# A change to a kernel

A Trainium2 kernel in raw Bass. Each change is traced through the code before it is run; then its result is given, and at the end why.

## The inputs

From the reference program:

~~~python
kernel_name = 'mk_gnn_ffn_d4_gnn_r32_be2b57'
~~~

The reference program's inputs, by name, type and shape:

~~~text
x: float32 [625, 768]
src: int32 [20000]
dst: int32 [20000]
L0_gnn_W1s: float32 [768, 768]
L0_gnn_b1s: float32 [768]
L0_gnn_W1d: float32 [768, 768]
L0_gnn_b1d: float32 [768]
L0_gnn_attn1: float32 [8, 96]
L0_gnn_ln1_w: float32 [768]
L0_gnn_ln1_b: float32 [768]
L0_gnn_Wos: float32 [768, 768]
L0_gnn_bos: float32 [768]
L0_gnn_Wod: float32 [768, 768]
L0_gnn_bod: float32 [768]
L0_gnn_attno: float32 [1, 768]
L0_gnn_lno_w: float32 [768]
L0_gnn_lno_b: float32 [768]
L0_ffn_router_w: float32 [768, 8]
L0_ffn_router_b: float32 [8]
L0_ffn_w1: float32 [8, 768, 3072]
L0_ffn_b1: float32 [8, 3072]
L0_ffn_w2: float32 [8, 3072, 768]
L0_ffn_b2: float32 [8, 768]
L1_gnn_W1: float32 [1024, 768]
L1_gnn_att_src1: float32 [8, 128]
L1_gnn_att_dst1: float32 [8, 128]
L1_gnn_b1: float32 [1024]
L1_gnn_W2: float32 [768, 1024]
L1_gnn_att_src2: float32 [1, 768]
L1_gnn_att_dst2: float32 [1, 768]
L1_gnn_b2: float32 [768]
L1_ffn_w_in: float32 [128, 768]
L1_ffn_g_in: float32 [768]
L1_ffn_w_out: float32 [768, 64]
L1_ffn_g_out: float32 [64]
L2_gnn_W: float32 [768, 768]
L2_gnn_b: float32 [768]
L2_ffn_gate_w: float32 [768, 6]
L2_ffn_gate_b: float32 [6]
L2_ffn_w1: float32 [6, 768, 96]
L2_ffn_b1: float32 [6, 96]
L2_ffn_w2: float32 [6, 96, 768]
L2_ffn_b2: float32 [6, 768]
L3_gnn_W1: float32 [768, 768]
L3_gnn_a_src1: float32 [4, 192]
L3_gnn_a_dst1: float32 [4, 192]
L3_gnn_b1: float32 [768]
L3_gnn_W2: float32 [768, 768]
L3_gnn_a_src2: float32 [4, 192]
L3_gnn_a_dst2: float32 [4, 192]
L3_gnn_b2: float32 [768]
L3_ffn_router_w: float32 [8, 768]
L3_ffn_router_b: float32 [8]
L3_ffn_expert_w: float32 [8, 768, 768]
L3_ffn_expert_b: float32 [8, 768]
~~~

## The kernel

This version passes the check below. Parts that the changes do not touch are left out, as marked.

~~~python
from contextlib import ExitStack
import numpy as np
import concourse.bass as bass
from concourse import mybir
F32 = mybir.dt.float32
BF16 = mybir.dt.bfloat16
F16 = mybir.dt.float16
F32R = mybir.dt.float32r
I32 = mybir.dt.int32
U32 = mybir.dt.uint32
ACT = mybir.ActivationFunctionType
ALU = mybir.AluOpType
AX_X = mybir.AxisListType.X
P = 128
SPLIT = 112
N = 625
R = 125
T = N // R
D = 768
# ... lines 20 to 23 left out
SLOTS = 8
# ... lines 25 to 36 left out
TU = 256
# ... lines 38 to 59 left out
HEADS = [
    dict(h=8, c=96, kind="table"),
    dict(h=1, c=768, kind="table"),
# ... lines 63 to 68 left out
LINEARS = [
# ... lines 70 to 89 left out
def units_before(n, kinds):
    return sum(T * s["h"] for s in HEADS[:n] if s["kind"] in kinds)
def build(nc, ins, out):
    ctx = ExitStack()
    with ctx:
        def sb(name, shape, dt=F32):
            return ctx.enter_context(nc.sbuf_tensor(name, shape, dt))
        def sem(name):
            return ctx.enter_context(nc.semaphore(name))
        def wait(eng, s, value):
            if isinstance(value, int) and value <= 0:
                return
            eng.wait_ge(s, value)
        logits8 = nc.dram_tensor("logits8", [N * N + SLOTS * P, 8], F32, kind="Internal").ap()
        logits1 = nc.dram_tensor("logits1", [N * N + SLOTS * P, 1], F32, kind="Internal").ap()
# ... lines 105 to 121 left out
        WB = sb("WB", [P, 2 * 6144])
        O = sb("O", [P, T, 1024])
        F = sb("F", [P, T, 1024])
        PB = sb("PB", [P, 3840])
        X = sb("X", [R, T, D])
        XN = sb("XN", [P, T, D])
# ... lines 128 to 143 left out
        rstd = sb("rstd", [R, T])
# ... lines 145 to 170 left out
        before = sb("before", [R, R])
# ... lines 172 to 183 left out
        Fz = F[:, :, :].rearrange("p t c -> p (t c)")
        Oz = O[:, :, :].rearrange("p t c -> p (t c)")
# ... lines 186 to 193 left out
        member = WB[:, 4608:4608 + (NQ * ET + 1) // 2].bitcast(BF16)[:, 0:NQ * ET].rearrange("p (b t) -> p b t", b=NQ)
        running = Fz[:, 3072:3072 + (NQ * ET + 1) // 2].bitcast(BF16)[:, 0:NQ * ET].rearrange("p (b t) -> p b t", b=NQ)
        spread = Oz[:, 0:NQ * ET].rearrange("p (b t) -> p b t", b=NQ)
        block_of = Fz[:, 2048:2048 + 2 * ET].rearrange("p (k t) -> p k t", k=2)
        bucket = Fz[:, 2370:2370 + ET]
        in_bucket, tiles_in, upto, until, lead, ends = [Fz[:, 2700 + 32 * k:2700 + 32 * k + NQ] for k in range(6)]
        tile_of, place_in, src1, dst1 = [F[:, k, GW:GW + ET] for k in range(4)]
        ohq = [(O if b < 15 else F)[:, b % 15 // 3 if b < 15 else 4, GW + 64 * (b % 3):GW + 64 * (b % 3) + 64].bitcast(F16)
               for b in range(NB)]
        ohv = [(Wz[:, D + EW * b:D + EW * (b + 1)] if b < 9 else PTz[:, EW * (b - 9):EW * (b - 8)] if b < 15
                else XTz[:, 4800:4800 + EW]).bitcast(F16) for b in range(NB)]
        block_at = Wz[:, D:D + 2 * ES].rearrange("p (k t) -> p k t", k=2)
        idT = Wz[:, 1300:1300 + 2 * P].bitcast(F16).rearrange("p (g n) -> p g n", g=2)
        oht = [O[:, k % 5, GW + 128 + 64 * (k // 5):GW + 192 + 64 * (k // 5)].bitcast(BF16) for k in (0, 1, 2, 3, 4)] \
            + [O[:, k, GW + 64 * j:GW + 64 * (j + 1)].bitcast(BF16) for k, j in ((2, 0), (2, 1), (3, 0))]
        ohs = [F[:, 1 + k % 4, GW + 64 * (k // 4):GW + 64 * (k // 4) + 64].bitcast(BF16) for k in range(8)]
        tgap = [O[:, k, GW:GW + P].bitcast(F16) for k in range(2)]
        tails = F[:, 0, GW + 152:GW + 152 + 8 * EU].rearrange("p (u h) -> p u h", u=EU)
        spread_ids = [WB[:, 1024 * b:1024 * (b + 1)].bitcast(F16) for b in range(2)]
        prod = [WB[:, 2048 + D * b:2048 + D * (b + 1)] for b in range(2)]
        ohT = [turned[0:R, b, :] for b in range(3)]
        large = [large_rows[0:R, 1 - side] for side in range(2)]
        little = [small_rows[0:R, 1 - side] for side in range(2)]
# ... lines 217 to 224 stand in the diff
        hidT = WB[0:64, 3072:3072 + N].rearrange("p (t n) -> p t n", t=T)
        uout = Fz[:, 256:256 + SU * D].rearrange("p (s d) -> p s d", s=SU)
        urows = Fz[:, 256 + SU * D:256 + 2 * SU * D].rearrange("p (s d) -> p s d", s=SU)
        hid = Fz[:, 256 + 2 * SU * D:256 + 2 * SU * D + 2 * FC * TU].rearrange("p (u n) -> p u n", u=2)
        uw1 = [XN[:, :, :].rearrange("p t d -> p (t d)")[:, G1 * u:G1 * (u + 1)] for u in range(2)]
        uw2 = [PB[:, G2 * u:G2 * (u + 1)] for u in range(2)]
        ysmall = XTz[0:P // 2, 0:D].rearrange("p (h d) -> p h d", h=2)
        picked = [PB[:, 0:T * D].rearrange("p (t d) -> p t d", t=T), O[:, :, 0:D]]
        def mask(of=None):
            return (of or NEG)[0:R, :, :].rearrange("p t n -> p (t n)")
        def par(slot, width, w=None):
            return PB[0:R, slot * width:slot * width + (w or width)]
        PS = ctx.enter_context(nc.psum_tensor("PS", [P, 8, 512], F32))
# ... lines 238 to 278 left out
        s_par = sem("params_loaded")
        s_pfree = sem("params_used")
        s_wl = [sem(f"linear_weights{u}") for u in range(2)]
        s_linp = sem("linear_in_psum")
# ... lines 283 to 304 left out
        s_lm = sem("masked_logits_ready")
# ... lines 306 to 310 left out
        s_out = sem("sums_evacuated")
# ... lines 312 to 349 left out
        s_mg = sem("hidden_ready")
        s_mb = sem("expert_in_psum")
        s_md = sem("expert_added")
        s_m2w = sem("small_experts_loaded")
# ... lines 354 to 358 left out
        s_bw = sem("bit_weights_loaded")
# ... lines 360 to 368 left out
        s_bq2 = sem("bit_hidden_rounded")
        s_bqt = sem("bit_hidden_transposed")
        s_bout = sem("bit_output_in_psum")
        s_badd = sem("bit_output_added")
        s_sec = sem("section_done")
        s_store = sem("output_stored")
        block = ctx.enter_context(nc.Block())
        PARAMS = [
            (768, ["L0_gnn_b1s", "L0_gnn_b1d", "L0_gnn_attn1", "L0_gnn_ln1_w", "L0_gnn_ln1_b"]),
            (768, ["L0_gnn_bos", "L0_gnn_bod", "L0_gnn_attno", "L0_gnn_lno_w", "L0_gnn_lno_b"]),
            (1024, ["L1_gnn_att_src1", "L1_gnn_att_dst1", "L1_gnn_b1"]),
            (768, ["L1_gnn_att_src2", "L1_gnn_att_dst2", "L1_gnn_b2"]),
            (768, ["L1_ffn_g_in", "L1_ffn_g_out"]),
            (768, ["L2_gnn_b"]),
            (768, ["L3_gnn_a_src1", "L3_gnn_a_dst1", "L3_gnn_b1"]),
            (768, ["L3_gnn_a_src2", "L3_gnn_a_dst2", "L3_gnn_b2"]),
        ]
        par_total = np.cumsum([0] + [len(p) for _, p in PARAMS]).tolist()
        LIN_W = ["L0_gnn_W1s", "L0_gnn_W1d", "L0_gnn_Wos", "L0_gnn_Wod", "L1_gnn_W1", "L1_gnn_W2",
                 "L2_gnn_W", "L3_gnn_W1", "L3_gnn_W2"]
        ROUTERS = [("L0_ffn_router_w", "L0_ffn_router_b"), ("L2_ffn_gate_w", "L2_ffn_gate_b"),
                   ("L3_ffn_router_w", "L3_ffn_router_b")]
        MIXB = ["L0_ffn_b2", "L2_ffn_b2", "L3_ffn_expert_b"]
        N_EXP = [8, 6, 8]
        @block.sync
        def _(sp):
# ... lines 395 to 404 stand in the diff
            def fill_tables():
                sp.wait_ge(s_zero, 1)
                zeros = NEG[:, :, :].rearrange("p t n -> p (t n)")
                flat8 = logits8[0:N * N].rearrange("n h -> (n h)").rearrange("(a p c) -> a p c", a=8, p=R)
                for a, b in ((0, SPLIT), (SPLIT, R)):
                    for k in range(8):
                        sp.dma_start(flat8[k, a:b], zeros[a:b]).then_inc(s_zeroed, 16)
                sp.wait_ge(s_low, 1)
                flat1 = logits1[0:N * N].rearrange("(p b) h -> p (b h)", p=R)
                for a, b in ((0, SPLIT), (SPLIT, R)):
                    sp.dma_start(flat1[a:b], C[a:b].rearrange("p t n -> p (t n)")).then_inc(s_zeroed, 16)
            def spread_targets(g):
                chunks = -(-ES // CH)
                sp.wait_ge(s_linp, 2 * T * (2 * g + 2))
                for c in range(chunks):
                    q = g * chunks + c
                    if c >= 2:
                        sp.wait_ge(s_tt, ES * g + CH * (c - 1))
                    a, b = CH * c, min(CH * (c + 1), ES)
                    sp.dma_start(spread_ids[q % 2][:, 0:(b - a) * 2 * P],
                                 node_ids[a:b].rearrange("(o t) p -> o (t p)", o=1).to_broadcast([P, (b - a) * 2 * P]))\
                      .then_inc(s_idb[q % 2], 16)
            def linear_weights(n):
                k, width, _ = LINEARS[n]
                sp.dma_start(wlin[n][:, 0:k * width], ins[LIN_W[n]]).then_inc(s_wl[n % 2], 16)
            def router(n):
                if n:
                    sp.wait_ge(s_mixp, T * n)
                    sp.wait_ge(s_comb, n)
                sp.dma_start(rw[:, :, 0:N_EXP[n]], ins[ROUTERS[n][0]]).then_inc(s_rw, 16)
                sp.dma_start(rb[:, 0:N_EXP[n]], ins[ROUTERS[n][1]].to_broadcast([R, N_EXP[n]])).then_inc(s_rw, 16)
                sp.dma_start(mixb[0:N_EXP[n], :], ins[MIXB[n]]).then_inc(s_rw, 16)
            in_two(lambda a, b: X[a:b], lambda a, b: ins["x"].rearrange("(t p) d -> p t d", p=R)[a:b], s_x)
            sp.dma_start(ident[:], ins["ident"]).then_inc(s_idx, 16)
            sp.dma_start(iota, ins["iota"]).then_inc(s_idx, 16)
            sp.dma_start(idx[:, 0:2 * ET], ins["edges"].rearrange("p t k -> p (t k)")).then_inc(s_idx, 16)
            linear_weights(0)
            for t, name in ((iota8[:], "iota8"), (iotaU[:], "iotaU"), (before[:], "before")):
# ... lines 443 to 455 stand in the diff
                    sp.dma_start(node_ids[P:ES], idT[0:ES - P, 1, :]).then_inc(s_idw, 16)
                    sp.wait_ge(s_idw, 32)
                spread_targets(g)
                if g == 0:
                    for k in range(SLOTS):
                        sp.wait_ge(s_sc[k], 16 * ((ES + SLOTS - 1 - k) // SLOTS))
                    for t in range(T):
                        if t == 1:
                            sp.wait_ge(s_whole, T)
                        if t >= 2:
                            sp.wait_ge(s_lm, 8 * (t - 1))
                        tile = logits8[0:N * N].rearrange("(t p n) h -> t p n h", t=T, p=R)[t]
                        in_two(lambda a, b: ltile[a:b, t % 2], lambda a, b: tile[a:b], s_lt[t % 2])
# ... lines 469 to 473 left out
            router(0)
# ... lines 475 to 504 left out
            first_load(0, expert)
            second_weights(0, 0, expert)
            first_load(1, expert)
            unit_loads(0)
            def units_from(u):
                with sp.If(units > u):
                    unit_loads(u)
                    if u + 1 < NU:
                        units_from(u + 1)
            units_from(1)
            sp.wait_ge(s_left, 1)
            sp.wait_ge(s_gat[T - 1], 32)
            linear_weights(4)
            linear_weights(5)
# ... lines 519 to 543 stand in the diff
                    sp.dma_start(uw3[u], expert[:, u * G3:(u + 1) * G3]).then_inc(s_m3w[u], 16)
            halves_of(0, ins["L3_ffn_expert_w"][0])
            with sp.Fori(1, 8) as e:
                halves_of(e, ins["L3_ffn_expert_w"][bass.ds(e, 1)].rearrange("o p n -> p (o n)"))
            sp.wait_ge(s_sec, 8)
            rows = out.rearrange("(t p) d -> p t d", p=R)
            in_two(lambda a, b: rows[a:b], lambda a, b: X[a:b], s_store)
            sp.wait_ge(s_store, 32)
        @block.gpsimd
        def _(pool):
            norms = [n for n in range(ROOTS) if n not in NOT_NORMS]
            def root(n, t):
                pool.wait_ge(s_mom, root_count(n, t))
                pool.tensor_tensor(rstd[:, t:t + 1], var[:, t:t + 1], mhalf[:, t:t + 1], ALU.pow).then_inc(s_root, 1)
            def rsqrt(n):
# ... lines 559 to 561 left out
                else:
                    pool.wait_ge(s_var, NOT_NORMS.index(n) + 1)
                    pool.tensor_tensor(degr[:] if n == 9 else rstd[:], degv[:] if n == 9 else var[:], mhalf[:], ALU.pow)\
# ... lines 565 to 576 left out
            def scatter(i, g):
                if i % 4 == 0:
                    pool.wait_ge(s_lg, -(-ES // 4) * g + i // 4 + 1)
                if g == 0:
                    wait(pool, s_sc[i % SLOTS], 16 * (i // SLOTS))
                    table, done = logits8, s_sc[i % SLOTS]
                else:
                    wait(pool, s_alt[i % SLOTS], 16 * (i // SLOTS))
                    table, done = logits1, s_alt[i % SLOTS]
                pool.indirect_dma_start(
                    out=table, out_offset=bass.IndirectOffsetOnAxis(ap=key[:, i:i + 1], axis=0),
# ... lines 588 to 604 left out
            blanks = [(table.rearrange("(a p b) d -> a p (b d)", a=units, p=P), a)
                      for table, units in ((slot_rows, NU + 1), (slot_outs, NU)) for a in range(units)]
# ... lines 607 to 617 left out
            for k in range(2):
                for t in range(T):
                    pool.indirect_dma_start(
                        out=slot_rows, out_offset=bass.IndirectOffsetOnAxis(ap=slots[:, k, t:t + 1], axis=0),
                        in_=XN[0:R, t, :], in_offset=None).then_inc(s_scr, 16)
# ... lines 623 to 645 left out
        def _(pe):
# ... lines 647 to 664 left out
            def blocks_of(q):
                n = min(4, ES - 4 * q)
                _, got = nc.values_load_multi_w_load_instructions(
                    idx[0:1, 8 * q:8 * q + 2 * n], engines=[mybir.EngineType.PE], min_val=0, max_val=T - 1,
                    skip_runtime_bounds_check_because="the sort gives blocks of real rows, and unfilled places block 0")
                return [(got[2 * k], got[2 * k + 1]) for k in range(n)]
            def node_rows(out, i, cd, cs, a, b, first=True):
                for side, c in ((0, cs), (1, cd)):
                    for part in (large, little):
                        mm = pe.matmul(out, ohT[i % 3][:, (1 - side) * P:(2 - side) * P],
                                       part[side][:, bass.ds(c, 1), a:b].rearrange("p o n -> p (o n)"),
                                       start=first, stop=side == 1 and part is little, skip_group_check=True)
                        first = False
                return mm
            def first_edges():
# ... lines 680 to 690 left out
                for i in range(ES):
# ... lines 692 to 701 left out
                    node_rows(zA, i, cd, cs, 512, GW, first=False).then_inc(s_za, 1)
# ... lines 703 to 734 left out
            def linear(n, between=None):
                kc, width, m = LINEARS[n]
                w = wlin[n][:, 0:kc * width].rearrange("p (k c) -> p k c", k=kc)
                hw = width // 2
                pe.wait_ge(s_wl[n % 2], 16 * (n // 2 + 1))
                for t in range(T):
                    pe.wait_ge(s_trc, 2 * T * m + 2 * t + 2)
                    for half in range(2):
# ... lines 743 to 747 left out
                        mm.then_inc(s_linp, 1)
                    if between:
                        between(t)
            def attend(n):
                h, c, kind = HEADS[n]["h"], HEADS[n]["c"], HEADS[n]["kind"]
                soft = units_before(n, ("table", "gat"))
                gat = units_before(n, ("gat",))
                every = units_before(n, ("table", "gat", "average"))
# ... lines 756 to 759 left out
                def broadcast(head):
                    wait(pe, s_v, gat + T * head)
                    for a, b in ((0, 512), (512, N)):
                        mm = pe.matmul(PSz[0:R, a:b], ident[0:h, head:head + 1].to_broadcast([h, R]),
# ... lines 764 to 777 left out
                def sum_up(s):
# ... lines 779 to 781 left out
                    wait(pe, s_out, every + s if wide else every + s - 1)
# ... lines 783 to 791 left out
                if kind == "table":
# ... lines 793 to 847 left out
            def mixture0():
# ... lines 849 to 860 left out
                def first(u, g, columns=TU):
# ... lines 862 to 900 left out
                def groups(u, columns):
                    for g in range(NG - 1):
                        first(u, g + 1, columns)
# ... lines 904 to 909 left out
                def unit(u):
# ... lines 911 to 916 left out
                    with pe.Else():
                        groups(u, TU)
                    first(u + 1, 0)
                pe.wait_ge(s_plan, 3)
                units = pe.value_load(nunits[0:1, 0:1], min_val=1, max_val=NU)
                for b in range(KD // 2):
                    turn(0, b)
                first(0, 0)
                unit(0)
                def units_from(u):
                    with pe.If(units > u):
                        unit(u)
                        if u + 1 < NU:
                            units_from(u + 1)
# ... lines 931 to 937 stand in the diff
                    for hf, (a, b) in enumerate(HALVES):
                        q = 2 * e + hf
                        wait(pe, s_mg, q - 3)
                        for k in range(KD):
                            mm = pe.matmul(PS[0:96, q % 4, 0:b - a], w1[:, e, k, :], XT[:, k, a:b],
                                           start=(k == 0), stop=(k == KD - 1))
                        mm.then_inc(s_ma, 1)
                    pe.wait_ge(s_mg, 2 * e + 2)
                    for t in range(T):
                        d = T * e + t
                        expert_out(d, t, d, [lambda t: hT[:, e % 2, t * R:(t + 1) * R]], [w2[:, e, :]])
            def mixture2():
                def two_experts(j):
                    for u in range(2):
                        pe.wait_ge(s_l3, j * 4 + 2 * u + 2)
                        for t in range(T):
                            d = u * T + t
                            wait(pe, s_md, MB3 + d + j * (2 * T) - 1)
                            for half in range(2):
                                for k in range(KD):
                                    for n, (a, b) in enumerate(((0, 0), (0, 1), (1, 0))):
# ... lines 959 to 968 left out
            def bit_layer():
                w1 = WB[:, 0:768].rearrange("p (k o) -> p k o", k=KD)
                pe.wait_ge(s_babs, 1)
                pe.matmul(PS[:, 4, 0:2], ones[:], ws[:, 0:2], start=True, stop=True).then_inc(s_bpe, 1)
                transpose_rows(5, O)
# ... lines 974 to 981 left out
                for t in range(T):
                    tr = pe.transpose(PSz[0:64, t * P:t * P + R], O[0:R, t, 0:64], ident[0:R, 0:R])
                tr.then_inc(s_bpe, 1)
                pe.wait_ge(s_bqt, 1)
                for t in range(T):
                    wait(pe, s_badd, t - 1)
                    for half in range(2):
                        mm = pe.matmul(PS[0:R, 4 * (t % 2) + 2 + half, 0:384], hidT[:, t, :],
                                       WB[0:64, 768 + half * 384:768 + (half + 1) * 384], start=True, stop=True)
                    mm.then_inc(s_bout, 1)
            pe.wait_ge(s_idx, 48)
            transpose_rows(0, XN)
# ... lines 994 to 999 left out
            transpose_rows(1, XN)
# ... lines 1001 to 1005 left out
            transpose_rows(2, XN)
# ... lines 1007 to 1012 left out
            transpose_rows(3, XN)
            linear(4)
            attend(2)
            transpose_rows(4, O)
# ... lines 1017 to 1019 left out
            transpose_rows(6, XN)
            linear(6)
            attend(4)
            transpose_rows(7, XN)
# ... lines 1024 to 1027 left out
            transpose_rows(8, XN)
            linear(7)
            attend(5)
            transpose_rows(9, O)
            linear(8)
            attend(6)
            transpose_rows(10, XN)
# ... lines 1035 to 1039 left out
        def _(act):
# ... lines 1041 to 1048 left out
            def round_table(g, side, tiles):
                for k, t in tiles:
                    act.wait_ge(s_frow, 2 * T * g + T * side + t + 1)
                    if k:
                        act.wait_ge(s_linp, 2 * T * (2 * g + k))
                    act.copy(large[side][:, t, :], (F, O)[side][0:R, t, 0:GW]).then_inc(s_hi, 1)
# ... lines 1055 to 1061 left out
            def edge_parts(g):
                chunks = -(-ES // CH)
                def turned_gap(i):
# ... lines 1065 to 1069 left out
                    act.activation(tgap[i % 2][0:R], spread_ids[q % 2][0:R, i % CH * 2 * P:(i % CH + 1) * 2 * P],
                                   ACT.Abs, bias=node[0:R], scale=-1.0).then_inc(s_tg, 1)
                def turned_onehot(i):
                    act.wait_ge(s_tg, ES * g + i + 1)
                    wait(act, s_zp, ES * g + i - 2)
                    act.activation(ohT[i % 3], tgap[i % 2][0:R], ACT.Relu, bias=ones[0:R, 0:1],
# ... lines 1076 to 1099 left out
            def attend(n):
                h, kind = HEADS[n]["h"], HEADS[n]["kind"]
                soft = units_before(n, ("table", "gat"))
                every = units_before(n, ("table", "gat", "average"))
# ... lines 1104 to 1111 left out
                for s in range(units + 2):
                    if kind == "gat" and s < units:
# ... lines 1114 to 1116 left out
                        act.activation(W[0:R, s % 4, :], PSz[0:R, 0:N], ACT.Identity, scale=-1.0,
                                       bias=a_d[:, t, head:head + 1]).then_inc(s_v, 1)
                    if kind != "average" and 1 <= s <= units:
                        v = s - 1
                        act.wait_ge(s_lm, soft + v + 1)
                        act.activation(W[0:R, v % 4, :], W[0:R, v % 4, :], ACT.Exp,
                                       bias=mn[:, v % 4:v % 4 + 1], scale=-1.0,
# ... lines 1124 to 1135 left out
            def elu_exp(g, t):
                act.wait_ge(s_neg, T * g + t + 1)
                act.activation(par(t % 2, D), par(t % 2, D), ACT.Exp).then_inc(s_elu, 1)
            def route(n):
# ... lines 1140 to 1142 left out
                for t in range(T):
                    a = act.activation(comb2[:, t, 0:e], LG[:, t, 0:e], ACT.Exp, bias=gate[:, 2, t:t + 1],
# ... lines 1145 to 1150 left out
            def mixture0():
# ... lines 1152 to 1163 left out
                def small_part(u, g):
                    wait(act, s_hl, (u * NG + g - 1) * FC)
                    for c in range(FC):
                        q = g * FC + c
                        act.wait_ge(s_ua, u * (NG * FC) + q + 1)
                        act.activation(hid[:, g % 2, c * TU:(c + 1) * TU], PS[:, q % 2, TU:2 * TU], ACT.Identity,
                                       bias=b1c[:, g % 2, c:c + 1]).then_inc(s_un, 1)
# ... lines 1171 to 1204 left out
                unit(0)
                def units_from(u):
                    with act.If(units > u):
                        unit(u)
                        if u + 1 < NU:
                            units_from(u + 1)
                units_from(1)
            def mixture1():
                hT = Oz[0:96, 0:2 * N].rearrange("p (u n) -> p u n", u=2)
                act.wait_ge(s_m2w, 48)
                for e in range(6):
                    wait(act, s_mb, T * (e - 1))
                    for hf, (a, b) in enumerate(HALVES):
# ... lines 1218 to 1224 stand in the diff
                    for half in range(2):
                        act.wait_ge(s_m3w[half], e * 16 + 16)
                        act.copy(w3s[:, 2 * u + half, 0, :], uw3[half]).then_inc(s_h3, 1)
                act.wait_ge(s_sec, 7)
                act.wait_ge(s_trc, 2 * T * 11)
                act.copy(XT2[:, 0, :, 0:N], XT[:, 0:KD, :]).then_inc(s_xh, 1)
                for e in range(2):
                    for half in range(2):
                        act.wait_ge(s_m3w[half], e * 16 + 16)
                        act.copy(w3s[:, 2 * e + half, 0, :], uw3[half]).then_inc(s_h3, 1)
                for u in range(2):
                    round_expert(2 + u, u)
                with act.Fori(2, 4) as j:
                    for u in range(2):
                        round_expert(j * 2 + u, u)
            def bit_layer():
                act.wait_ge(s_bw, 32)
                act.wait_ge(s_bclr, 1)
                act.activation(WB[:, 1536:2304], WB[:, 0:768], ACT.Abs, accum_out=ws[:, 0:1])
                act.activation(WB[0:64, 2304:3072], WB[0:64, 768:1536], ACT.Abs, accum_out=ws[0:64, 1:2])\
                   .then_inc(s_babs, 1)
                for t in range(T):
                    act.wait_ge(s_by, t + 1)
                    act.activation(F[0:R, t, 0:D], O[0:R, t, 0:D], ACT.Abs).then_inc(s_bya, 1)
                transpose_rows(5)
                act.wait_ge(s_bh, 1)
                act.activation(F[0:R, 0:T, 0:64], O[0:R, 0:T, 192:256], ACT.Silu).then_inc(s_bsil, 1)
                act.wait_ge(s_by2, 1)
                act.activation(F[0:R, 0:T, 512:576], O[0:R, 0:T, 64:128], ACT.Abs).then_inc(s_bya, 1)
                act.wait_ge(s_bpe, 3)
                act.copy(hidT, PSz[0:64, 0:T * P].rearrange("h (t n) -> h t n", t=T)[:, :, 0:R]).then_inc(s_bqt, 1)
            transpose_rows(0)
            round_tables(0)
# ... lines 1258 to 1281 left out
            mixture1()
            transpose_rows(8)
            attend(5)
            transpose_rows(9)
            attend(6)
            transpose_rows(10)
            route(2)
            mix_bias(2)
            mixture2()
        @block.vector
        def _(dve):
            linked = [0]
            def link(ins):
                linked[0] += 1
                ins.then_inc(s_link, 1)
                dve.wait_ge(s_link, linked[0])
            def params(g):
                dve.wait_ge(s_par, 16 * par_total[g + 1])
                return PARAMS[g][0]
            def rows(t, buf, width=D):
                return buf[0:R, t, 0:width]
            def moments(t, src):
                for half in range(2):
                    ins = dve.bn_stats(stats[:, t, half, :], src[0:R, t, half * 384:(half + 1) * 384])
                link(ins)
                link(dve.bn_aggr(mv[:, t, :], stats[:, t].rearrange("p h s -> p (h s)")))
                dve.tensor_scalar(var[:, t:t + 1], mv[:, t, 1:2], LN_EPS, None, ALU.add).then_inc(s_mom, 1)
            def layer_norm(n, src, dst, tr=None, w=None, b=None, width=D, measured=False):
                ahead = 2
                for t in range(0 if measured else ahead):
                    moments(t, src)
                for t in range(T):
                    if not measured and t + ahead < T:
                        moments(t + ahead, src)
                    dve.wait_ge(s_root, root_count(n, t))
                    if w is None:
                        ins = dve.tensor_scalar(rows(t, dst), rows(t, src), mv[:, t, 0:1], rstd[:, t:t + 1],
                                                ALU.subtract, ALU.mult)
                    else:
                        link(dve.scalar_tensor_tensor(out=rows(t, dst), in0=rows(t, src), scalar=mv[:, t, 0:1],
                                                      in1=w, op0=ALU.subtract, op1=ALU.mult))
                        ins = dve.scalar_tensor_tensor(out=rows(t, dst), in0=rows(t, dst), scalar=rstd[:, t:t + 1],
                                                       in1=b, op0=ALU.mult, op1=ALU.add)
                    if tr is not None:
                        ins.then_inc(s_rows, 1)
                if tr is None:
                    link(ins)
            def rank_buckets():
# ... lines 1330 to 1347 left out
                link(dve.tensor_tensor(member, bucket.rearrange("p (b t) -> p b t", b=1).to_broadcast([P, NQ, ET]),
                                       iota[:, 0:NQ].rearrange("p (b t) -> p b t", t=1).to_broadcast([P, NQ, ET]),
                                       ALU.is_equal))
            def scan_buckets():
                link(dve.tensor_tensor_scan(running.rearrange("p b t -> p (b t)"), ones[:, 0:1].to_broadcast([P, NQ * ET]),
# ... lines 1353 to 1361 left out
                while shift < NQ:
                    dve.tensor_copy(new[:, 0:shift], old[:, 0:shift])
                    link(dve.tensor_tensor(new[:, shift:NQ], old[:, shift:NQ], old[:, 0:NQ - shift], ALU.add))
                    old, new, shift = new, until if new is upto else upto, 2 * shift
# ... lines 1366 to 1432 left out
            def split_rows_of(g, side, t, order):
                dve.wait_ge(s_hi, 2 * T * g + order + 1)
                dve.tensor_tensor(little[side][:, t, 0:GW], (F, O)[side][0:R, t, 0:GW], large[side][:, t, :].bitcast(F32),
                                  ALU.subtract).then_inc(s_lo, 1)
            def edge_rows(n, g, side, between=None):
                buf = (F, O)[side]
                for t in range(T):
                    for half in range(2):
                        q = 2 * T * n + 2 * t + half
                        dve.wait_ge(s_linp, q + 1)
                        dve.tensor_tensor(buf[0:R, t, half * 384:(half + 1) * 384], PS[0:R, 4 + q % 4, 0:384],
                                          PB[0:R, side * D + half * 384:side * D + (half + 1) * 384], ALU.add)\
# ... lines 1445 to 1448 left out
                    link(dve.scalar_tensor_tensor(out=TMP[:, 0:D], in0=rows(t, buf), scalar=0.2,
                                                  in1=par(2, D), op0=ALU.mult, op1=ALU.mult))
# ... lines 1451 to 1462 left out
            def whole_rows(g):
                dve.wait_ge(s_zp, ES * (g + 1))
                for t in range(T):
                    dve.tensor_tensor(rows(t, F), little[0][:, t, 0:D].bitcast(F32), large[0][:, t, 0:D].bitcast(F32),
# ... lines 1467 to 1477 left out
            def first_edges():
                def weigh_end(i):
                    dve.wait_ge(s_tc, i + 1)
                    wait(dve, s_hd, i - 1)
                    dve.scalar_tensor_tensor(out=prod[i % 2][:, 512:D], in0=zA[:, 0:D - 512], scalar=0.0,
                                             in1=PB[:, 2 * D + 512:3 * D], op0=ALU.max, op1=ALU.mult).then_inc(s_wa, 1)
                def weigh_start(i):
                    dve.wait_ge(s_zp, i + 1)
                    dve.scalar_tensor_tensor(out=prod[i % 2][:, 0:512], in0=zB, scalar=0.0,
                                             in1=PB[:, 2 * D:2 * D + 512], op0=ALU.max, op1=ALU.mult).then_inc(s_mul, 1)
# ... lines 1488 to 1511 left out
            def second_edges():
                def halves(ap):
                    return ap.rearrange("p (a c) -> p a c", a=2)
                def weigh(i):
                    dve.wait_ge(s_tc, ES + i + 1)
                    dve.wait_ge(s_hd, ES + i - 1)
                    dve.scalar_tensor_tensor(out=halves(prod[i % 2]), in0=zw[i % 4][:, :, 0:HB], scalar=0.0,
                                             in1=halves(PB[:, 2 * D:3 * D]), op0=ALU.max, op1=ALU.mult,
# ... lines 1520 to 1526 left out
            def attend(n, onto_x=False, settled=None):
                h, c, kind = HEADS[n]["h"], HEADS[n]["c"], HEADS[n]["kind"]
                soft = units_before(n, ("table", "gat"))
                gat = units_before(n, ("gat",))
                every = units_before(n, ("table", "gat", "average"))
                units = T * h
                place = unit_place(n)
                def front(s):
# ... lines 1535 to 1549 left out
                    dve.tensor_tensor_reduce(out=w, in0=src, in1=NEG[0:R, t, :], scale=1.0, scalar=-NEGBIG / 10,
                                             op0=ALU.add, op1=ALU.min, accum_out=mn[:, r:r + 1]).then_inc(s_lm, 1)
# ... lines 1552 to 1556 left out
                def evacuate(s):
# ... lines 1558 to 1564 left out
                    to = X if onto_x else O
# ... lines 1566 to 1569 left out
                    if onto_x:
                        dve.scalar_tensor_tensor(out=o, in0=i, scalar=scale, in1=o, op0=ALU.mult, op1=ALU.add)\
                           .then_inc(s_out, 1)
                        if head == h - 1:
                            dve.wait_ge(s_out, every + s + 1)
                            moments(t, X)
                    else:
                        dve.tensor_scalar(o, i, scale, None, ALU.mult).then_inc(s_out, 1)
                for s in range(units + 3):
# ... lines 1579 to 1582 left out
                    if s >= 3:
                        evacuate(s - 3)
                        if settled:
                            dve.wait_ge(s_out, every + s - 2)
                            settled(s - 3)
                dve.wait_ge(s_out, every + units)
            def negative_part(g, t):
                dve.tensor_scalar(par(t % 2, D), rows(t, O), 0.0, None, ALU.min).then_inc(s_neg, 1)
            def elu(g, t):
                dve.wait_ge(s_elu, T * g + t + 1)
                link(dve.scalar_tensor_tensor(out=rows(t, O), in0=par(t % 2, D), scalar=-1.0, in1=rows(t, O),
                                              op0=ALU.add, op1=ALU.max))
                if g == 0:
                    link(dve.tensor_tensor(rows(t, O), rows(t, O), rows(t, XN), ALU.add))
                moments(t, O)
            def graph_norm(g, t):
                dve.wait_ge(s_root, root_count(1 + g, t))
                link(dve.scalar_tensor_tensor(out=rows(t, O), in0=rows(t, O), scalar=mv[:, t, 0:1], in1=par(3, D),
                                              op0=ALU.subtract, op1=ALU.mult))
                ins = dve.scalar_tensor_tensor(out=rows(t, XN if g == 0 else O), in0=rows(t, O),
                                               scalar=rstd[:, t:t + 1], in1=par(4, D), op0=ALU.mult, op1=ALU.add)
                if g == 0:
                    ins.then_inc(s_rows, 1)
                else:
                    link(ins)
                    link(dve.tensor_tensor(X[:, t, :], X[:, t, :], rows(t, O), ALU.add))
                    moments(t, X)
            def normal_rows(n, t):
                dve.wait_ge(s_root, root_count(n, t))
                dve.tensor_scalar(rows(t, XN), X[:, t, :], mv[:, t, 0:1], rstd[:, t:t + 1],
# ... lines 1613 to 1639 left out
            def attention_terms(n, width, h):
                for t in range(T):
                    hw = width // 2
                    for half in range(2):
                        q = 2 * T * n + 2 * t + half
                        dve.wait_ge(s_linp, q + 1)
# ... lines 1646 to 1648 left out
                    for side, (tmp, a) in enumerate(((TMP, a_s), (TMP2, a_d))):
                        link(dve.tensor_tensor(tmp[:, 0:width], rows(t, F, width), par(side, width), ALU.mult))
# ... lines 1651 to 1654 left out
            def scaled_rows(n):
                for t in range(T):
                    for half in range(2):
                        q = 2 * T * n + 2 * t + half
                        dve.wait_ge(s_linp, q + 1)
                        dve.tensor_scalar(F[0:R, t, half * 384:(half + 1) * 384], PS[0:R, 4 + q % 4, 0:384],
                                          dinv[:, t:t + 1], None, ALU.mult).then_inc(s_line, 1)
            def bias_relu(width, slot):
                for t in range(T):
                    link(dve.tensor_tensor(rows(t, O, width), rows(t, O, width), par(slot, width), ALU.add))
                    ins = dve.tensor_scalar(rows(t, O, width), rows(t, O, width), 0.0, None, ALU.max)
                    ins.then_inc(s_rows, 1)
            def bias_to_x(slot):
                for t in range(T):
                    ins = dve.tensor_tensor(X[:, t, :], X[:, t, :], par(slot, D), ALU.add)
# ... lines 1670 to 1885 left out
                   .then_inc(s_xl, 1)
                for e in range(2):
                    split_expert(e, e)
                two_experts(0)
                with dve.Fori(1, 3) as j:
                    two_experts(j)
                two_experts(3, more=False)
            def bit_layer():
                dve.memset(ws[:], 0.0).then_inc(s_bclr, 1)
                params(4)
                for t in range(T):
                    ins = dve.tensor_tensor_reduce(out=rows(t, O), in0=rows(t, XN), in1=rows(t, XN), scale=1.0,
                                                   scalar=0.0, op0=ALU.mult, op1=ALU.add, accum_out=bs[0:R, 0, t:t + 1])
                link(ins)
# ... lines 1900 to 1906 stand in the diff
                link(dve.tensor_scalar(ws[:, 3:4], PS[:, 4, 1:2], 1.0 / (64 * D), 1.0e-5, ALU.mult, ALU.max))
                link(dve.reciprocal(ws[:, 4:6], ws[:, 2:4]))
                for w, k in ((WB[:, 0:768], 4), (WB[0:64, 768:1536], 5)):
                    np_ = w.shape[0]
                    link(dve.tensor_scalar(w, w, ws[0:np_, k:k + 1], -1.0, ALU.mult, ALU.max))
                    link(dve.tensor_scalar(w, w, ROUND, ROUND + 1.0, ALU.add, ALU.min))
                    ins = dve.tensor_scalar(w, w, ROUND, None, ALU.subtract)
                ins.then_inc(s_bwq, 1)
                def quantise(width, src_abs, at, k):
                    for t in range(T):
                        dve.wait_ge(s_bya, (t + 1) if k == 0 else (T + 1))
                        ins = dve.tensor_reduce(bs[0:R, 1 + k, t:t + 1], src_abs(t), AX_X, ALU.max)
                    link(ins)
                    link(dve.tensor_scalar(bs[0:R, 1 + k, :], bs[0:R, 1 + k, :], 1.0e-5, None, ALU.max))
# ... lines 1921 to 1924 left out
                    for t in range(T):
                        y, q = at(t)
# ... lines 1927 to 1933 left out
                quantise(D, lambda t: rows(t, F), lambda t: (rows(t, O), rows(t, O)), 0)
                dve.wait_ge(s_bpe, 2)
                for t in range(T):
                    ins = dve.tensor_scalar(O[0:R, t, 128:256], PS[0:R, 5 + t // 3, (t % 3) * P:(t % 3 + 1) * P],
                                            bs[0:R, 5, t:t + 1], None, ALU.mult)
                ins.then_inc(s_bh, 1)
                dve.wait_ge(s_bh, 1)
                dve.wait_ge(s_bsil, 1)
                link(dve.tensor_tensor(O[0:R, 0:T, 0:64], F[0:R, 0:T, 0:64], O[0:R, 0:T, 128:192], ALU.mult))
                for t in range(T):
                    ins = dve.tensor_tensor_reduce(out=O[0:R, t, 64:128], in0=O[0:R, t, 0:64], in1=O[0:R, t, 0:64],
                                                   scale=1.0, scalar=0.0, op0=ALU.mult, op1=ALU.add,
                                                   accum_out=bs[0:R, 7, t:t + 1])
                link(ins)
                dve.tensor_scalar(var[:], bs[0:R, 7, :], 1.0 / 64, 1.0e-6, ALU.mult, ALU.add).then_inc(s_var, 1)
# ... lines 1949 to 1955 stand in the diff
                quantise(64, lambda t: F[0:R, t, 512:576], lambda t: (O[0:R, t, 64:128], O[0:R, t, 0:64]), 1)
                for t in range(T):
                    dve.wait_ge(s_bout, t + 1)
                    bank = 4 * (t % 2) + 2
                    dve.scalar_tensor_tensor(out=in_halves(X[:, t, :]), in0=PS[0:R, bank:bank + 2, 0:384],
                                             scalar=bs[0:R, 6, t:t + 1], in1=in_halves(X[:, t, :]),
                                             op0=ALU.mult, op1=ALU.add).then_inc(s_badd, 1)
                    dve.wait_ge(s_badd, t + 1)
                    moments(t, X)
            def announce(s):
                dve.nop().then_inc(s, 1)
            def section_end():
                announce(s_sec)
# ... lines 1969 to 1971 left out
            layer_norm(0, X, XN, tr=0)
# ... lines 1973 to 1981 left out
            for g in range(2):
                params(g)
# ... lines 1984 to 2000 left out
                announce(s_pfree)
# ... lines 2002 to 2009 left out
            params(2)
# ... lines 2011 to 2014 left out
            announce(s_pfree)
            params(3)
# ... lines 2017 to 2019 left out
            announce(s_pfree)
            section_end()
            layer_norm(5, X, XN, measured=True)
            bit_layer()
            announce(s_pfree)
            section_end()
            layer_norm(8, X, XN, tr=6, measured=True)
# ... lines 2027 to 2033 left out
            params(5)
# ... lines 2035 to 2038 left out
            announce(s_pfree)
            section_end()
            layer_norm(10, X, XN, tr=7, measured=True)
# ... lines 2042 to 2046 left out
            layer_norm(11, X, XN, tr=8, measured=True)
            params(6)
# ... lines 2049 to 2053 left out
            announce(s_pfree)
            params(7)
# ... lines 2056 to 2058 left out
            announce(s_pfree)
            section_end()
            layer_norm(12, X, XN, tr=10, measured=True)
# ... lines 2062 to 2067 left out
def _layout(inputs):
    a = {k: np.ascontiguousarray(v) for k, v in inputs.items()}
    def cols(w):
        k = w.shape[0] // P
        return np.ascontiguousarray(w.reshape(k, P, w.shape[1]).transpose(1, 0, 2).reshape(P, -1))
    out = {"x": a["x"]}
    ends = np.stack([a["src"], a["dst"]], -1)
    ends = np.concatenate([ends, ends[:ET * P - E]])
    out["edges"] = np.ascontiguousarray(ends.reshape(ET, P, 2).transpose(1, 0, 2))
    out["iota"] = np.ascontiguousarray(np.broadcast_to(np.arange(N, dtype=np.float32), (P, N)))
    out["iota8"] = np.ascontiguousarray(np.broadcast_to(np.arange(8, dtype=np.float32), (P, 8)))
    out["iotaU"] = np.ascontiguousarray(np.broadcast_to(np.arange(NU + 1, dtype=np.float32), (P, NU + 1)))
    out["before"] = np.triu(np.ones((R, R), np.float32), 1)
    out["ident"] = np.eye(P, dtype=np.float32)
    out["attc"] = np.ascontiguousarray(np.stack([a["L0_gnn_attn1"].reshape(KD, P).T,
                                                 a["L0_gnn_attno"].reshape(KD, P).T], 1))
    feature = np.arange(D).reshape(KD, P).T
    hm = np.zeros((P, 2, KD, 8), np.float32)
# ... lines 2086 to 2093 left out
    out["L1_ffn_w_out"] = np.ascontiguousarray(a["L1_ffn_w_out"].T)
# ... lines 2095 to 2101 left out
    out["L0_ffn_w1"] = np.ascontiguousarray(np.concatenate([w1, b1], 2))
    out["L0_ffn_w2"] = np.ascontiguousarray(
        a["L0_ffn_w2"].reshape(8, NG, FC, P, D).transpose(0, 1, 3, 2, 4).reshape(8 * NG, P, -1))
    out["L2_ffn_w1"] = np.ascontiguousarray(a["L2_ffn_w1"].reshape(6, KD, P, 96).transpose(2, 0, 1, 3).reshape(P, -1))
    out["L2_ffn_w2"] = np.ascontiguousarray(a["L2_ffn_w2"].transpose(1, 0, 2).reshape(96, -1))
    out["L2_ffn_b1"] = np.ascontiguousarray(a["L2_ffn_b1"].T)
    out["L3_ffn_expert_w"] = np.ascontiguousarray(
# ... lines 2109 to 2113 left out
def kernel(**inputs):
# ... lines 2115 to 2118 left out
    for name, v in _layout(inputs).items():
        arrays["in_" + name] = v
        aps[name] = nc.dram_tensor("in_" + name, v.shape, mybir.dt.from_np(v.dtype), kind="ExternalInput").ap()
# ... lines 2122 to 2125 left out
~~~

## The check

Each version is built for the chip and then run in the instruction-level simulator with its race detector on. The run must end, and the outputs must be finite and agree with the reference within bounds. A version can fail by a data race, a semaphore race, a deadlock, NaN or inf, wrong values, a read of memory that it has not written, or a refusal by the build. The simulator fills memory that was never written with NaN and refuses most reads of bytes that still belong to an earlier tile. The race detector takes semaphore waits and drains, with what follows from them, as order. Queue order serves between TensorE's matmuls and transposes, except in the row-tile case below; on another engine it does not order a compute instruction's write after an earlier compute instruction's read, whatever the distance. It also counts as data races, when nothing orders them, two engines on one PSUM bank and 32-partition quadrant, reads included; two matmuls from different row tiles of one tiling mode into one bank and quadrant; and two Pool instructions in which different Q7 cores both read or both write the same 16 partitions, the cores being counted from each operand's start partition. A wait on an engine's compute instruction covers its earlier compute instructions. Most reads of SBUF or PSUM bytes last written under another tensor's name are refused, padding included.

## Change 1, to the kernel above

~~~diff
--- before.py
+++ after.py
@@ -217,8 +217,8 @@
         ltile = WB[0:R, 0:10000].rearrange("p (u n h) -> p u n h", u=2, h=8)
         ltile1 = WB[0:R, 0:T * N].rearrange("p (t n) -> p t n", t=T)
         blank = NEG[:, :, :].rearrange("p t n -> p (t n)")[:, 0:D * 2]
-        wlin = [WB[:, (0 if n % 2 else 7680) if n < 4 else 6144 * (n % 2):][:, 0:6144 if n >= 4 else 4608]
-                for n in range(9)]
+        wlin = [WB[:, at:at + 6144 if n in (4, 5) else at + 4608]
+                for n, at in enumerate((7680, 0, 7680, 0, 0, 6144, 6144, 7680, 0))]
         TMP = W[:, :, :].rearrange("p a b -> p (a b)")[0:R, 0:1024]
         TMP2 = W[:, :, :].rearrange("p a b -> p (a b)")[0:R, 1024:2048]
         uw3 = [C[:, :, :].rearrange("p t n -> p (t n)")[:, 0:G3], NEG[:, :, :].rearrange("p t n -> p (t n)")[:, 0:G3]]
@@ -395,10 +395,10 @@
             def in_two(out, rows, sem):
                 for a, b in ((0, SPLIT), (SPLIT, R)):
                     sp.dma_start(out(a, b), rows(a, b)).then_inc(sem, 16)
-            def params(g):
-                wait(sp, s_pfree, g)
+            def params(g, free=None, first=0):
+                wait(sp, s_pfree, g if free is None else free)
                 width, names = PARAMS[g]
-                for k, name in enumerate(names):
+                for k, name in enumerate(names, first):
                     n = ins[name].shape[1]
                     sp.dma_start(PB[:, k * width:k * width + n], ins[name].to_broadcast([P, n]))\
                       .then_inc(s_par, 16)
@@ -443,13 +443,15 @@
                 sp.dma_start(t, ins[name]).then_inc(s_const, 16)
             linear_weights(1)
             for g in range(2):
-                params(g)
                 if g == 0:
+                    params(g)
                     fill_tables()
                 else:
-                    sp.wait_ge(s_out, units_before(g, ("table",)))
+                    sp.wait_ge(s_lm, 8 * (T - 1))
                     linear_weights(2)
+                    sp.wait_ge(s_lm, 8 * T)
                     linear_weights(3)
+                    params(g)
                 if g == 0:
                     sp.wait_ge(s_idc, 1)
                     sp.dma_start(node_ids[0:P], idT[:, 0, :]).then_inc(s_idw, 16)
@@ -519,25 +521,26 @@
             sp.wait_ge(s_sec, 2)
             params(2)
             params(3)
-            sp.wait_ge(s_sec, 3)
-            params(4)
+            params(4, 3, 3)
             sp.dma_start(WB[:, 0:768], ins["L1_ffn_w_in"]).then_inc(s_bw, 16)
             sp.dma_start(WB[0:64, 768:1536], ins["L1_ffn_w_out"]).then_inc(s_bw, 16)
+            sp.wait_ge(s_linp, 2 * T * 6)
+            linear_weights(6)
+            params(5, 4)
+            sp.wait_ge(s_linp, 2 * T * 7)
+            linear_weights(7)
             sp.wait_ge(s_sec, 4)
-            params(5)
-            linear_weights(6)
-            sp.wait_ge(s_sec, 5)
             router(1)
             sp.dma_start(WB[:, 0:3456], ins["L2_ffn_w1"]).then_inc(s_m2w, 16)
-            sp.dma_start(WB[0:96, 3456:3456 + 4608], ins["L2_ffn_w2"]).then_inc(s_m2w, 16)
-            sp.dma_start(WB[0:96, 8064:8070], ins["L2_ffn_b1"]).then_inc(s_m2w, 16)
+            sp.dma_start(WB[0:96, 3456:3462], ins["L2_ffn_b1"]).then_inc(s_m2w, 16)
+            sp.wait_ge(s_sec, 5)
+            sp.dma_start(Fz[0:96, 0:4608], ins["L2_ffn_w2"]).then_inc(s_m2w, 16)
             sp.wait_ge(s_sec, 6)
             params(6)
-            linear_weights(7)
             linear_weights(8)
             params(7)
+            router(2)
             sp.wait_ge(s_sec, 7)
-            router(2)
             def halves_of(e, expert):
                 for u in range(2):
                     wait(sp, s_l3, e * 2 + u - 1)
@@ -931,7 +934,7 @@
                 units_from(1)
             def mixture1():
                 w1 = WB[:, 0:3456].rearrange("p (e k f) -> p e k f", e=6, k=KD)
-                w2 = WB[0:96, 3456:3456 + 4608].rearrange("p (e d) -> p e d", e=6)
+                w2 = Fz[0:96, 0:4608].rearrange("p (e d) -> p e d", e=6)
                 hT = Oz[0:96, 0:2 * N].rearrange("p (u n) -> p u n", u=2)
                 pe.wait_ge(s_m2w, 48)
                 for e in range(6):
@@ -1218,7 +1221,7 @@
                         q = 2 * e + hf
                         act.wait_ge(s_ma, q + 1)
                         act.activation(hT[:, e % 2, a:b], PS[0:96, q % 4, 0:b - a], ACT.Gelu,
-                                       bias=WB[0:96, 8064 + e:8065 + e]).then_inc(s_mg, 1)
+                                       bias=WB[0:96, 3456 + e:3457 + e]).then_inc(s_mg, 1)
             def mixture2():
                 def round_expert(e, u):
                     wait(act, s_mb, MB3 + (e - 1) * T)
@@ -1900,7 +1903,7 @@
                 dve.tensor_scalar(var[:], bs[0:R, 0, :], 1.0 / D, 1.0e-6, ALU.mult, ALU.add).then_inc(s_var, 1)
                 dve.wait_ge(s_rstd, 1)
                 for t in range(T):
-                    dve.scalar_tensor_tensor(out=rows(t, O), in0=rows(t, XN), scalar=rstd[:, t:t + 1], in1=par(0, D),
+                    dve.scalar_tensor_tensor(out=rows(t, O), in0=rows(t, XN), scalar=rstd[:, t:t + 1], in1=par(3, D),
                                              op0=ALU.mult, op1=ALU.mult).then_inc(s_by, 1)
                 dve.wait_ge(s_bpe, 1)
                 dve.tensor_scalar(ws[:, 2:3], PS[:, 4, 0:1], 1.0 / (P * D), 1.0e-5, ALU.mult, ALU.max)
@@ -1949,7 +1952,7 @@
                 dve.wait_ge(s_rstd, 2)
                 for t in range(T):
                     ins = dve.scalar_tensor_tensor(out=O[0:R, t, 64:128], in0=O[0:R, t, 0:64],
-                                                   scalar=rstd[:, t:t + 1], in1=PB[0:R, D:D + 64],
+                                                   scalar=rstd[:, t:t + 1], in1=PB[0:R, 4 * D:4 * D + 64],
                                                    op0=ALU.mult, op1=ALU.mult)
                 ins.then_inc(s_by2, 1)
                 dve.wait_ge(s_by2, 1)
~~~

### Trace

1. Hunks in order.
- `wlin`: WB offsets become 7680, 0, 7680, 0, 0, 6144, 6144, 7680, 0. Widths are 6144 for n=4,5 and 4608 otherwise.
- `params(g, free, first)`: new wait value on `s_pfree` and first PB slot; increments `s_par`.
- `for g in range(2)`: linear weights 2 and 3 wait on `s_lm` (32, 40) in place of `s_out`; `params(1)` goes after them.
- SP tail: `params(4, 3, 3)` without `s_sec` 3; `linear_weights(6)` after `s_linp` 60; `params(5, 4)`; `linear_weights(7)` after `s_linp` 70; routers 1 and 2 earlier; `L2_ffn_b1` to WB 3456:3462; `L2_ffn_w2` to Fz 0:4608.
- PE `w2`, ACT bias: new addresses. DVE bit layer: `par(3, D)` and PB 4D:4D+64.

2. `wlin`. The conditional binds as `at : (at + 6144 if ... else at + 4608)`. n=4 gives 0:6144, n=5 gives 6144:12288, n=6 gives 6144:10752, n=7 gives 7680:12288, n=8 gives 0:4608. WB has 12288 columns, so all fit. Widths are 6*1024 = 6144 for W1 of L1, 8*768 = 6144 for its W2, and 6*768 = 4608 for the rest, as the printed parameter widths suggest; `LINEARS` itself is left out.

3. Can linear weights 2 overwrite a live `ltile`? `ltile` halves are WB 0:5000 and 5000:10000, with tile t in half t%2. Tiles 1 and 3 use the upper half. `s_lm` counts one per unit, eight per tile, and is incremented by the instruction that reads `src`. At 32, tiles 0 to 3 are read, so 7680:12288 is clear of the upper half. Tile 4 is in 0:5000 and is read at 40, before weights 3 go to 0:4608. The SP loop itself uses `8 * (t - 1)` to reuse a half, the same count. The loads of all five tiles come earlier on SP, so neither wait blocks itself.

4. Weights 3, then `spread_targets(1)`: it writes WB 0:2048 after `s_linp` 40, when linears 0 to 3 are done. `params(1)` still waits for `s_pfree` 1, and DVE has waited for `s_par` 80 by then. Closed.

5. Bytes of `params(4, 3, 3)`. `enumerate(names, 3)` gives k = 3, 4: PB 2304:3072 and 3072:3136. `params(3)` writes three names of width 768, PB 0:2304. `params(2)` used three slots of 1024, 0:3072, released at `s_pfree` 3. So slots 3 and 4 are free, and DVE reads them as `par(3, D)` and `PB[0:R, 4 * D:4 * D + 64]`. Addresses agree.

6. Count of `s_par`. PARAMS lengths are 5, 5, 3, 3, 2, 1, 3, 3, so `par_total` is 0, 5, 10, 13, 16, 18, 19, 22, 25. DVE `params(3)` waits for 16*16 = 256; `params(4)` waits for 16*18 = 288. SP now runs `params(3)` (wait `s_pfree` 3, three DMAs) and straight after it `params(4, 3, 3)` (wait `s_pfree` 3, already met, two DMAs). No wait stands between the two groups.

7. Can the wait for 256 be met by other increments? Before `params(3)` the semaphore stands at 208, since DVE waited for it before announcing `s_pfree` 3. Five DMAs are then in flight, worth 80, against a threshold needing 48. The two DMAs of group 4 can supply 32 and one DMA of group 3 supplies 16: the sum is 256 with two of the three rows `L3`-slot 0:2304 not landed (here the L1 second attention vectors and bias). The Trainium skill, on DMA semaphores, says that two DMAs in flight sharing one semaphore let a threshold pass before the earlier one has landed, and that completion is not FIFO per issuing engine. Queue order on SP therefore does not close it.

8. Did the former code have this? It placed `sp.wait_ge(s_sec, 3)` and a wait for `s_pfree` 4 before group 4. Both follow DVE's wait for 256, so only group 3 could meet it. That guard is removed and nothing printed replaces it; the `s_pfree` value 3 is the very one group 3 uses.

9. Group 5 in the same way: `params(5, 4)` waits for `s_pfree` 4, which DVE announces after the `params(3)` work, before `bit_layer` reaches `params(4)`. SP also needs `s_linp` 60, met by then. So the one DMA of group 5 (16) can help meet 288 while one of group 4 is missing. A second instance of the same fault. Its bytes, PB 0:768, are free since group 3 is released.

10. Weights 6 and 7. `s_linp` 60 means linear 5 has read 6144:12288. The bit layer uses 0:3697, so 6144:10752 does not meet it. Weights 7 overlap 6 in 7680:10752, but wait for `s_linp` 70, the end of linear 6. `s_wl[0]` goes to 64 and `s_wl[1]` to 64, each after its previous wait has passed. Linear 6 needs `s_wl[0]` 64, `s_bw` and group 5, all issued before the SP stops at 70, so no cycle.

11. Bit weights in WB 0:1536 are loaded after `s_pfree` 3, when linear 4 (0:6144) is done; linear 5 reads above 6144. Closed.

12. Mixture 1. w1 and b1 go to WB 0:3462 after `s_sec` 4, past `hidT`. w2 goes to F columns 0:4608 of 5120 after `s_sec` 5, when the L2 attention has ended. PE and ACT views match these addresses, and `s_m2w` still sums to 48. DVE's mixture code is left out, so its use of F is not settled here. `linear_weights(8)` at 0:4608 waits for `s_sec` 6.

13. Routers. `router(1)` waits for `s_mixp` 5 and `s_comb` 1, `router(2)` for 10 and 2, and the latter also follows `s_sec` 6. No mixed increments on `s_rw` appear.

14. Weighing: steps 7 and 9 stand. The fault is in the program's structure on every schedule: the DVE wait `s_par` >= 256 can be met by increments of group 4. It is met at L1's second attention, ahead of the 288 case. Stale PB reads follow from it, but the wait itself is what is ambiguous, so the forecast is a semaphore race on `s_par`, with a reported data race on PB as the next likeliest form.

Verdict before the run: it fails with a semaphore race (chance of passing: 9 in 100).

### Result

The version failed with a semaphore race.

~~~text
SemaphoreRace: DVE (I-72894) waits for semaphore $137 params_loaded >= 256, which can be met by SP (I-2623) (incremented it to 224), SP (I-2624) (incremented it to 240), SP (I-2625) (incremented it to 256) and also by SP (I-2625) (incremented it to 256), SP (I-2627) (incremented it to 272), SP (I-2628) (incremented it to 288): on hardware the wait may pass after either.
~~~

## Trying a fix

Step 7 names this fault: I-2623 to I-2625 are group 3's DMAs and I-2627 and I-2628 group 4's, with `params_loaded` >= 256 between them. Step 9's wait for 288 is exposed alike. SP must let each earlier group land first; one wait in `params` covers both.

~~~diff
--- before.py
+++ after.py
@@ -398,4 +398,5 @@
             def params(g, free=None, first=0):
                 wait(sp, s_pfree, g if free is None else free)
+                wait(sp, s_par, 16 * par_total[g])
                 width, names = PARAMS[g]
                 for k, name in enumerate(names, first):
~~~

SP now waits for 256 before group 4 and 288 before group 5, so increments that a DVE wait did not count follow those it counted. Each new value is the total already issued, so no deadlock arises, and group 0 waits for nothing. The early loads stay. The remaining risk is a fault hidden behind this one, likeliest in left-out users of F during mixture 1 or of WB around linear weights 2, 6 and 7; it weighs moderately. Chance of passing: 82 in 100.

The patched version passed the check.

The run confirms that the `s_par` race is gone and that no second fault shows in the simulator; the patched version was not run on a chip. It does not test the 288 wait apart from the 256 one. The patch cures the fault. It gives up the overlap of group 3's loads with group 4's, and of group 4's with group 5's, and SP's later loads queue behind these waits; the early placements and addresses stay.

## Why change 1 failed

The Trainium skill's DMA page decides the case: two DMAs in flight on one semaphore can fill each other's threshold, and completion is not FIFO per issuing engine. An increment that a wait does not count is safe once it is ordered after the wait, or after those increments that the wait counted. A chip would be exposed too (not run there).

In the kernel before the change, `sp.wait_ge(s_sec, 3)` and `s_pfree` 4 put group 4 after DVE's wait for 256.

The trace in hindsight. The forecast was right, and steps 6 to 8 decided it.

Step 3, "7680:12288 is clear of the upper half": it overlaps 5000:10000 in 7680:10000, and what protects it is that tiles 1 and 3 have been read at `s_lm` 32.

Step 7, "`L3`-slot 0:2304": the rows are L1's, `L1_gnn_att_src2`, `L1_gnn_att_dst2` and `L1_gnn_b2`.

Step 9's second instance, at 288, is not named in the message. In the patched version SP waits for `s_par` 288 before it issues group 5, so that increment cannot stand in for one of group 4.

Steps 3, 12 and 13 rest partly on left-out lines. The patched version keeps their moves of weights and routers, and they raised no objection in the simulator.

To carry over. When DMA loads are moved earlier past a wait, recount every threshold on their shared semaphore: if the increments that can be in flight exceed what the wait still needs, order the next group after that wait, or make the issuing engine wait for the total already issued before it issues the next group, or give the early group its own semaphore and make every waiter on that one ask for its full total.
